# A change to a kernel

A Trainium2 kernel in raw Bass for eight cores. Each change is traced through the code before it is run; then its result is given, and at the end why.

## The inputs

From the reference program:

~~~python
kernel_name = 'mk_flamingo_gated_d1_seqx_r2_7ab65c'
~~~

The reference program's inputs, by name, type and shape, before any split over the cores:

~~~text
x: float32 [4, 1024, 512]
ctx_1024: float32 [4, 2048, 512]
mask_BxS2_ik0: int32 [4, 2048]
g_xattn: float32 [1]
g_ffn: float32 [1]
L0_xattn_Wq: float32 [512, 512]
L0_xattn_bq: float32 [512]
L0_xattn_Wk: float32 [512, 512]
L0_xattn_bk: float32 [512]
L0_xattn_Wv: float32 [512, 512]
L0_xattn_bv: float32 [512]
L0_ffn_m1: float32 [512, 64]
L0_ffn_m2: float32 [64, 32, 64]
L0_ffn_mb: float32 [32, 64]
L0_ffn_w1: float32 [512, 32, 64]
L0_ffn_w2: float32 [64, 32, 512]
L0_ffn_b2: float32 [512]
~~~

## The kernel

This version passes the check below. Parts that the changes do not touch are left out, as marked.

~~~python
from collections import namedtuple
from contextlib import ExitStack
from math import prod
import concourse.bass as bass
from concourse import mybir
F32 = mybir.dt.float32
F16 = mybir.dt.float16
I32 = mybir.dt.int32
ACT = mybir.ActivationFunctionType
ALU = mybir.AluOpType
AX_X = mybir.AxisListType.X
P = 128
B, SQ, SKV, D, H = 4, 1024, 2048, 512, 16
CORES = 8
W = D // H
SCALE = float(W) ** -0.5
MASKED = 10000.0
EPS = 1e-5
D1, D2 = 32, 64
DFF = D1 * D2
DL = 64
KT = D // P
FT = DFF // P
N = 512
BANKS = 8
HG = P // W
GROUPS = H // HG
CC = SKV // N
JT = SKV // P
ST = N // P
HALF = KT // 2
LN_STEPS = 10
HI0, HI1, LO, MASK_ROW, ONE_ROW, ROWS = 0, W, 2 * W, 3 * W, 3 * W + 1, 3 * W + 2
ITEMS = HG * ST * CC
assert N * CORES == B * SQ
def item_column(h, s, c):
    return (h * ST + s) * CC + c
def chunk_items(g, c):
    return [("max", g, c, h, s) for h in range(HG) for s in range(ST)]
LEAD = 2
SETS = [(c, g, s) for c, g in ((0, 0), (0, 1), (1, 0), (1, 1), (2, 0), (3, 0), (2, 1)) for s in range(ST)]
TURN_AFTER = SETS.index((CC - 1, 0, ST - 1))
LATER = chunk_items(1, CC - 1)
# ... lines 44 to 48 left out
def carve(arena, at, shape, dt):
    size = prod(shape) * (4 if dt in (F32, I32) else 2)
    view = arena[:, at // 2:(at + size) // 2]
    if dt != F16:
        view = view.bitcast(dt)
    names = "abcd"[:len(shape)]
    sizes = dict(zip(names, shape))
    return view.rearrange(f"p ({' '.join(names)}) -> p {' '.join(names)}", **sizes)
ARENA = 91136
AT_STAGE = {1: 0, 0: 8192, 2: 16384}
AT_W = {"k": 24576, "v": 32768, "q": 40960}
AT_SPILL, AT_PAIR_H, AT_PAIR_L = 49152, 57344, 65536
AT_OUT_H, AT_MASK, AT_ONES = 73728, 86016, 90112
AT_PROBS = {(0, 0): AT_STAGE[1], (0, 1): AT_W["k"], (1, 0): AT_W["v"], (1, 1): AT_PAIR_H}
AT_SUMS = (AT_PAIR_L, AT_OUT_H)
# ... lines 64 to 90 left out
def norm_root(act, n, small, sqrt_done, step):
    act.wait_ge(step, LN_STEPS * n + 4)
    act.activation(small[:, 1, :], small[:, 0, :], ACT.Sqrt).then_inc(sqrt_done, 1)
def pair_product(pe, out, left, right, tiles=range(KT), start=True, stop=True):
    for k in tiles:
        (lh, ll), (rh, rl) = left(k), right(k)
        pe.matmul(out, lh, rh, start=start and k == tiles[0], stop=False)
        pe.matmul(out, lh, rl, start=False, stop=False)
        last = pe.matmul(out, ll, rh, start=False, stop=stop and k == tiles[-1])
    return last
def project(nc, ctx, arena, ident, banks, x, ctxT, mask, WqT, WkT, WvT, bq, bk, stacks, V, maxima, neg_max, shift, shift_loaded, w1, w2,
            w_spilled, spill_stored, g_attn, g_ffn, gate):
    K, Q = stacks
    RING = 4
    STAGES = 3
    LOADS = ["k", "c0", "x", "q", "v", "c1", "c2", "c3"]
    load_of = {name: n for n, name in enumerate(LOADS)}
    SPLITS = ["k", "c0", "q", "v", "c1", "c2", "c3"]
    split_of = {name: n for n, name in enumerate(SPLITS)}
    PAIR = {"c0": 0, "x": 1, "c1": 1, "c2": 0, "c3": 1}
    STEPS = [("K", 0, m) for m in range(GROUPS)] + [("T", 0, k) for k in range(KT)]
# ... lines 112 to 115 left out
    def number(kind, c, at):
        return STEPS.index((kind, c, at))
    SPILL_RING = 4
    SPILL_COLS = DFF // 2
    SPILLS = 2 * KT * DFF // SPILL_COLS
    SPILL_F = SPILL_COLS // D
    OUT_RING = 4
    _first = number("K", 1, 1)
    SPILL_STEPS = [_first + (len(STEPS) - _first) * i // SPILLS for i in range(SPILLS)]
    C3_PIECE = sum(n < number("V", 1, ST - 1) for n in SPILL_STEPS)
    FIRST_SET = number("V", 0, 0)
    assert FIRST_SET + len(SETS) == len(STEPS)
    TURN_STEP = FIRST_SET + TURN_AFTER + 2
    two_step = [n for n, step in enumerate(STEPS) if step[0] != "V"]
    LOS = {n: i for i, n in enumerate(two_step)}
    def sb(name, shape, dt):
        return ctx.enter_context(nc.sbuf_tensor(name, shape, dt))
    def sem(name):
        return ctx.enter_context(nc.semaphore("p_" + name))
# ... lines 135 to 138 left out
    pair_l = carve(arena, AT_PAIR_L, (2, KT, N), F16)
    out_h = carve(arena, AT_OUT_H, (3, GROUPS, N), F16)
    out_l = V[:, 3 * ST:, :].rearrange("p j d -> p (j d)").bitcast(F16).rearrange("p (i g n) -> p i g n", i=2, g=GROUPS)
    mask_spread = V[:, 2 * ST:3 * ST, :].rearrange("p j d -> p (j d)").bitcast(I32)
# ... lines 143 to 181 left out
    HIGHS, LOWS = 16 * 2 * HG, 16 * HG
    ROW_DMAS = 2 + GROUPS
    SET_AT, LOWEST = 1, -3.0e38
    def wait_loaded(eng, name, half):
        n = load_of[name]
        eng.wait_ge(loaded[n % STAGES][half], 16 * (n // STAGES + 1))
    def hi_number(name, half):
        return 2 * half + split_of[name] if name in ("k", "c0") else 2 * split_of[name] + half
    def spill_place(n):
        return part(source(("c1", "c2")[n % SPILL_RING // 2]), n % 2)
    def spill_out(n):
        pair, half = (w_pair["q"], spill_pair)[n % OUT_RING // 2], n % 2
        return pair[:, :, half * HALF:(half + 1) * HALF, :]
    def part(tensor, half):
        return tensor[:, half * HALF:(half + 1) * HALF, :]
    def source(name):
        return stage[load_of[name] % STAGES]
    def split_to(name, pairs, w):
        return pairs[:, PAIR[name]] if name[0] == "c" else w[name]
    def hi_buffer(kind, c):
        return 2 if kind == "Q" else c % 2
    def lo_buffer(kind, c):
        turn = ["K0", "Q0", "K1", "K2", "K3"].index(f"{kind}{c}")
        return turn % 2, [None, None, low_stored["K0"], low_stored["Q0"], low_stored["K1"]][turn]
    def bank_of(n):
        return banks[:, RING + n % RING if STEPS[n][0] == "T" else n % RING, :]
    def sets_of(c):
        return [i for i, item in enumerate(SETS) if item[0] == c]
    def sync(sp):
        srcs = {"k": WkT, "v": WvT, "q": WqT}
        def load(name, halves=range(2)):
            n = load_of[name]
            for half in halves:
                to = part(stage[n % STAGES], half)
                if name == "x":
                    src = x[half * HALF * P:(half + 1) * HALF * P, :].rearrange("(s p) d -> p s d", p=P)
# ... lines 218 to 221 left out
                else:
                    src = srcs[name][half * HALF * P:(half + 1) * HALF * P, :].rearrange("(k p) o -> p k o", p=P)
                sp.dma_start(to, src).then_inc(loaded[n % STAGES][half], 16)
        def store(out, kind, c):
            sp.wait_ge(lo_done, LOS[number(kind, c, GROUPS - 1)] + 1)
            hi, lo = out_h[:, hi_buffer(kind, c)], out_l[:, lo_buffer(kind, c)[0]]
            low_at, high_at = (LO, (HI0, HI1)) if kind == "K" else (HI1, (HI0, LO))
            def rows(at, src, stored):
                for h in range(HG):
                    to = out[at:at + W, h, c] if kind == "K" else out[at:at + W, :, h, :]
                    sp.dma_start(to, src[h * W:(h + 1) * W]).then_inc(stored[f"{kind}{c}"], 16)
            rows(low_at, lo, low_stored)
            for at in high_at:
                rows(at, hi, high_stored)
        for half in range(2):
            load("k", [half])
# ... lines 238 to 245 left out
        sp.dma_start(mask_spread, mask[0:CC, :].rearrange("c n -> (c n)").partition_broadcast(P)).then_inc(spread_loaded, 16)
        for n, g in enumerate((g_attn, g_ffn)):
            sp.dma_start(gate[:, 0, n:n + 1], g.partition_broadcast(P)).then_inc(gates_loaded, 16)
        sp.wait_ge(bank_filled, number("T", 0, KT - 1) + 1)
# ... lines 250 to 266 left out
    def gpsimd(pool):
# ... lines 268 to 273 left out
        def split_lo_of(name):
            for half in range(2):
                pool.wait_ge(split_hi, hi_number(name, half) + 1)
                pool.tensor_tensor(part(split_to(name, pair_l, w_l), half), part(source(name), half),
                                   part(split_to(name, pair_h, w_h), half), ALU.subtract
                                   ).then_inc(split_lo[name], 1)
        def spill_load(n):
            m = n % (SPILLS // 2)
            if n < SPILLS // 2:
                src = w1[m // 2 * P:(m // 2 + 1) * P, m % 2 * SPILL_COLS:(m % 2 + 1) * SPILL_COLS].rearrange(
                    "p (f d) -> p f d", d=D)
            else:
                src = w2[m * SPILL_F * P:(m + 1) * SPILL_F * P, :].rearrange("(f p) d -> p f d", p=P)
            pool.dma_start(spill_place(n), src).then_inc(spill_loaded[n % SPILL_RING], 16)
        def spill_split(n):
            pool.wait_ge(spill_hi, n + 1)
            to = spill_out(n)
            pool.tensor_tensor(to[:, 1], spill_place(n), to[:, 0], ALU.subtract).then_inc(spill_lo, 1)
            pool.wait_ge(spill_lo, n + 1)
            pool.dma_start(w_spilled[n].rearrange("p i (f d) -> p i f d", d=D), to).then_inc(spill_stored[n % OUT_RING], 16)
            if n + SPILL_RING < SPILLS:
                spill_load(n + SPILL_RING)
        pool.wait_ge(ln_step, LN_STEPS)
        split_lo_of("q")
        split_lo_of("v")
        for i, name in enumerate(("c1", "c2")):
            split_lo_of(name)
            pool.wait_ge(split_lo[name], 2)
            spill_load(2 * i)
            spill_load(2 * i + 1)
        for n in range(SPILLS):
            if n == C3_PIECE:
                split_lo_of("c3")
            spill_split(n)
    def scalar(act):
        def split(name, halves=range(2)):
            if name == "c1":
                act.wait_ge(bank_filled, number("Q", 0, GROUPS - 1) + 1)
            elif name == "c2":
                act.wait_ge(bank_filled, number("V", 0, ST - 1) + 1)
            elif name == "c3":
                act.wait_ge(bank_filled, number("V", 1, ST - 1) + 1)
            for half in halves:
                wait_loaded(act, name, half)
                act.activation(part(split_to(name, pair_h, w_h), half), part(source(name), half), ACT.Copy
                               ).then_inc(split_hi, 1)
        def leave(n):
            kind, c, at = STEPS[n]
            bank = bank_of(n)
            if kind == "K" and c >= 2 and at == 0:
                act.wait_ge(high_stored[f"K{c - 2}"], HIGHS)
            if kind == "K" and c >= 2:
                act.wait_ge(set_filled, 2 * (sets_of(c - 2)[-1] + 1))
            act.wait_ge(bank_filled, n + 1)
            if kind == "V":
                if c == 2:
                    act.wait_ge(spread_ready, 1)
                if c == 3:
                    act.wait_ge(low_stored["K2"], LOWS)
                    act.wait_ge(low_stored["K3"], LOWS)
                act.activation(V[:, c * ST + at, :], bank, ACT.Copy).then_inc(values_out, 1)
                return
            if kind == "K":
                ins = act.activation(out_h[:, hi_buffer(kind, c), at, :], bank, ACT.Identity, bias=bk_f[:, at:at + 1])
            elif kind == "Q":
                if at == 0:
                    act.wait_ge(bias_ready, 1)
                ins = act.activation(out_h[:, hi_buffer(kind, c), at, :], bank, ACT.Identity, bias=bq_s[:, at:at + 1])
            else:
                ins = act.activation(pair_h[:, PAIR["x"], at, :], bank, ACT.Copy)
            ins.then_inc(hi_done, 1)
        def spill_hi_of(n):
            act.wait_ge(spill_loaded[n % SPILL_RING], 16 * (n // SPILL_RING + 1))
            if n >= OUT_RING:
                act.wait_ge(spill_stored[n % OUT_RING], 16 * (n // OUT_RING))
            act.activation(spill_out(n)[:, 0], spill_place(n), ACT.Copy).then_inc(spill_hi, 1)
        act.wait_ge(ident_ready, 1)
        act.activation(warm[:], ident[:, 0:1], ACT.Sqrt)
        for half in range(2):
            split("k", [half])
            split("c0", [half])
        norm_root(act, 0, small, sqrt_done, ln_step)
        split("q")
        act.wait_ge(consts_loaded, 16 * 2)
        for n, (kind, c, at) in enumerate(STEPS):
            leave(n)
            if (kind, at) == ("T", KT - 1):
                split("v")
            if (kind, at) == ("Q", GROUPS - 1):
                split("c1")
            if (kind, c, at) == ("V", 0, ST - 1):
                split("c2")
            if (kind, c, at) == ("V", 1, ST - 1):
                split("c3")
            if (kind, c, at) == ("K", 2, 0):
                act.wait_ge(gates_loaded, 16 * 2)
                act.activation(gate[:, 1, :], gate[:, 0, :], ACT.Tanh)
            if n in SPILL_STEPS:
                spill_hi_of(SPILL_STEPS.index(n))
    def vector(dve):
        def weight_lo(name, halves=range(2)):
            for half in halves:
                dve.wait_ge(split_hi, hi_number(name, half) + 1)
                dve.tensor_tensor(part(split_to(name, pair_l, w_l), half), part(source(name), half),
                                  part(split_to(name, pair_h, w_h), half), ALU.subtract).then_inc(split_lo[name], 1)
        def leave(n):
            kind, c, at = STEPS[n]
            bank = bank_of(n)
            if kind == "V":
                return
            if kind in "KQ" and at == 0:
                before = lo_buffer(kind, c)[1]
                if before is not None:
                    dve.wait_ge(before, LOWS)
            dve.wait_ge(hi_done, LOS[n] + 1)
            if kind == "T":
                ins = dve.tensor_tensor(pair_l[:, PAIR["x"], at, :], bank, pair_h[:, PAIR["x"], at, :], ALU.subtract)
            else:
                bias = bk_f if kind == "K" else bq_s
                ins = dve.scalar_tensor_tensor(out_l[:, lo_buffer(kind, c)[0], at, :], bank, bias[:, at:at + 1],
                                               out_h[:, hi_buffer(kind, c), at, :], ALU.add, ALU.subtract)
            ins.then_inc(lo_done, 1)
        def maximum(i, h):
            c, g, s = SETS[i]
            bank, column = banks[:, RING + h, :], item_column(h, s, c)
            if h == 0 or h == HG - 1:
                dve.wait_ge(set_filled, 2 * i + (1 if h == 0 else 2))
            dve.tensor_tensor_reduce(out=bank, in0=bank, in1=mask_b[:, c * N:(c + 1) * N], scale=1.0, scalar=LOWEST,
                                     op0=ALU.add, op1=ALU.max, accum_out=maxima[:, g, column:column + 1]
                                     ).then_inc(set_free, 1)
        def first_shift():
            dve.wait_ge(pads_ready, 1)
            dve.wait_ge(set_free, HG * (TURN_AFTER + 1))
            dve.tensor_reduce(neg_max[:, 0:HG * ST], maxima[:, 0, :].rearrange("p (r c) -> p r c", c=CC),
                              AX_X, ALU.max, negate=True).then_inc(neg_max_ready, 1)
        def turn():
            dve.wait_ge(turn_filled, 1)
            dve.tensor_copy(shift[:, 0, :], banks[0:HG * ST, RING, 0:P]).then_inc(turn_left, 1)
        def norm_rows():
            rows = source("x")
            for s in range(ST):
                wait_loaded(dve, "x", s // HALF)
                last = dve.bn_stats(stats[:, s, :], rows[:, s, :])
            last.then_inc(ln_step, 1)
            norm_statistics(dve, 0, moments, stats, small, ln_step)
            norm_scale(dve, 0, small, sqrt_done, ln_step, SCALE)
            dve.wait_ge(ln_step, 9)
            for s in range(ST):
                last = dve.tensor_scalar(rows[:, s, :], rows[:, s, :], moments[:, 2, s:s + 1], small[:, 4, s:s + 1],
                                         ALU.subtract, ALU.mult)
            last.then_inc(ln_step, 1)
        for half in range(2):
            weight_lo("k", [half])
            weight_lo("c0", [half])
        norm_rows()
        dve.wait_ge(consts_loaded, 16 * 2)
        dve.tensor_scalar(bq_s[:], bq_f[:], SCALE, None, ALU.mult).then_inc(bias_ready, 1)
        for n, (kind, c, at) in enumerate(STEPS):
            if n > 0:
                leave(n - 1)
            if (kind, at) == ("Q", 1):
                dve.wait_ge(spread_loaded, 16)
                dve.tensor_scalar(mask_b[:], mask_spread, MASKED, -MASKED, ALU.mult, ALU.add).then_inc(spread_ready, 1)
            if n == FIRST_SET:
                dve.wait_ge(spread_ready, 1)
            if n == TURN_STEP - 1:
                first_shift()
            if n == TURN_STEP:
                turn()
            if n >= FIRST_SET:
                for h in range(HG):
                    maximum(n - FIRST_SET, h)
        leave(len(STEPS) - 1)
    def tensor(pe):
        def weight(name, cols):
            return lambda k: (w_h[name][:, k, cols], w_l[name][:, k, cols])
        def moving(name, cols=slice(0, N)):
            return lambda k: (pair_h[:, PAIR[name], k, cols], pair_l[:, PAIR[name], k, cols])
        def leaving(n):
            if STEPS[n][0] == "V":
                pe.wait_ge(values_out, sum(step[0] == "V" for step in STEPS[:n + 1]))
            else:
                pe.wait_ge(lo_done, LOS[n] + 1)
        def step(n):
            kind, c, at = STEPS[n]
            bank = bank_of(n)
            cols = slice(at * P, (at + 1) * P)
            if kind == "T":
                if at == 0:
                    pe.wait_ge(ident_ready, 1)
                    pe.wait_ge(ln_step, LN_STEPS)
                for s in range(ST):
                    last = pe.transpose(bank[:, s * P:(s + 1) * P], source("x")[:, s, cols], ident[:])
                last.then_inc(bank_filled, 1)
                return
            leaving(n - RING)
            if kind == "V" and (c, at) == (0, 0):
                pe.wait_ge(split_lo["v"], 2)
            left, right = {"K": (weight("k", cols), moving(f"c{c}")),
                           "V": (moving(f"c{c}", cols), weight("v", slice(0, D)))}[kind]
            for k in range(KT):
                if kind == "K" and at == 0 and k % HALF == 0:
                    pe.wait_ge(split_lo[f"c{c}"], k // HALF + 1)
                last = pair_product(pe, bank, left, right, [k], start=(k == 0), stop=(k == KT - 1))
                if k == KT - 1:
                    last.then_inc(bank_filled, 1)
                if k == 0 and n == TURN_STEP:
                    turn()
                if k == SET_AT:
                    maxima_set(n - FIRST_SET)
        def queries():
            def products(w, lo, last):
                for m in range(GROUPS):
                    n = number("Q", 0, m)
                    cols = slice(m * P, (m + 1) * P)
                    if w is w_h and not lo:
                        pe.wait_ge(lo_done, LOS[number("K", 0, m)] + 1)
                    for k in range(KT):
                        if m == 0 and w is w_h:
                            pe.wait_ge(lo_done if lo else hi_done, LOS[number("T", 0, k)] + 1)
                        x = pair_l if lo else pair_h
                        ins = pe.matmul(bank_of(n), w["q"][:, k, cols], x[:, PAIR["x"], k, :],
                                        start=(w is w_h and not lo and k == 0), stop=(last and k == KT - 1))
                    if last:
                        ins.then_inc(bank_filled, 1)
            pe.wait_ge(split_hi, hi_number("q", 1) + 1)
            products(w_h, False, False)
            pe.wait_ge(split_lo["q"], 2)
            products(w_l, False, False)
            products(w_h, True, True)
        def first_keys():
            groups = [slice(m * P, (m + 1) * P) for m in range(GROUPS)]
            def products(w, pair, half, start=False):
                for m, cols in enumerate(groups):
                    for k in range(half * HALF, (half + 1) * HALF):
                        pe.matmul(banks[:, m, :], w["k"][:, k, cols], pair[:, PAIR["c0"], k, :],
                                  start=start and k == 0, stop=False)
            pe.wait_ge(split_hi, hi_number("c0", 0) + 1)
            products(w_h, pair_h, 0, True)
            pe.wait_ge(split_lo["k"], 1)
            products(w_l, pair_h, 0)
            pe.wait_ge(split_lo["c0"], 1)
            products(w_h, pair_l, 0)
            pe.wait_ge(split_lo["k"], 2)
            pe.wait_ge(split_lo["c0"], 2)
            for m, cols in enumerate(groups):
                pair_product(pe, banks[:, m, :], weight("k", cols), moving("c0"), range(HALF, KT), start=False
                             ).then_inc(bank_filled, 1)
        def maxima_set(i):
            c, g, s = SETS[i]
            pe.wait_ge(hi_done, LOS[number("K", c, g)] + 1)
            if c == 0 and s == 0:
                pe.wait_ge(hi_done, LOS[number("Q", 0, g)] + 1)
            if i == TURN_STEP - FIRST_SET:
                pe.wait_ge(turn_left, 1)
            for h in range(HG):
                if i > 0 and h == 0:
                    pe.wait_ge(set_free, HG * i - 1)
                if i > 0 and h == HG - 1:
                    pe.wait_ge(set_free, HG * i)
                rows = slice(h * W, (h + 1) * W)
                last = pe.matmul(banks[:, RING + h, :], out_h[rows, hi_buffer("Q", 0), g, s * P:(s + 1) * P],
                                 out_h[rows, hi_buffer("K", c), g, :], start=True, stop=True)
                if h >= HG - 2:
                    last.then_inc(set_filled, 1)
        def turn():
            pe.wait_ge(neg_max_ready, 1)
            pe.wait_ge(set_free, HG * (TURN_STEP - FIRST_SET - 1) + 1)
            pe.transpose(banks[:, RING, 0:P], neg_max[:], ident[:]).then_inc(turn_filled, 1)
        first_keys()
        for n in range(number("T", 0, 0), number("Q", 0, 0)):
            step(n)
        queries()
        for n in range(FIRST_SET, len(STEPS)):
            step(n)
    return Stage(sync, gpsimd, scalar, vector, tensor, {
        "bank_filled": bank_filled, "steps": len(STEPS), "values_out": values_out, "set_free": set_free,
        "rows_stored": rows_stored, "rows": 16 * ROW_DMAS, "high_stored": high_stored, "highs": HIGHS,
        "low_stored": low_stored, "lows": LOWS, "c3_split": split_lo["c3"]})
def attend(nc, ctx, arena, before, ident, banks, x, bv, stacks, V, maxima, neg_max, shift, shift_loaded, w_spilled, spill_stored,
           x_f, heads, den, gate, w1_h, w1_l, w2_h, w2_l, m1, m2, mb, m1_f, m1_h, m1_l, m2_f, m2_1, m2_2, m1_ready, m2_ready, bias_ready):
    K, Q = stacks
    PAIRS = JT // 2
    UNITS = GROUPS * PAIRS
    QUADS = UNITS // 2
    QUADS_OF = PAIRS // 2
    SCORES = 2 * HG
    SCORE_RING, SLOT_RING, SUM_BANK, O_BANK, DEN_BANK = 3, 2, 5, 6, 7
    SLOT_BANK = SCORE_RING
    LAST_RING = SCORE_RING + 1
    LAST_SCORE = SCORES * PAIRS * (GROUPS - 1)
    assert LAST_SCORE % SCORE_RING == 0
    SPREAD = PAIRS * (GROUPS - 1) - 1
    EVEN = len(LATER) - 1
    items_of = [list(range(EVEN * u // SPREAD, EVEN * (u + 1) // SPREAD)) if u < SPREAD else [] for u in range(UNITS)]
    items_of[SPREAD] = [EVEN]
    SHARE_AT, VALUES_AT = (2, 5), 2
    TURN_AT = HG
    ZERO_AT, HI_AT = UNITS - 7, UNITS - 4
    RESIDUAL_AT = (3, 5, 7, 9)
    M1_AT = (12, 8)
    BIAS_HI, BIAS_LO = 0, W
    def score_bank(n):
        return n % SCORE_RING if n < LAST_SCORE else (n - LAST_SCORE) % LAST_RING
    def sums_before(quad):
        return 3 * quad - (quad == QUADS)
    def pool_heads(g):
        return HG - 1 if g < GROUPS - 1 else HG // 2
    def sum_banks(g):
        return banks[:, SUM_BANK + 1 - (HG - pool_heads(g)):SUM_BANK + 1, :]
    def sb(name, shape, dt):
        return ctx.enter_context(nc.sbuf_tensor(name, shape, dt))
    def sem(name):
        return ctx.enter_context(nc.semaphore("a_" + name))
    probs = {at: carve(arena, AT_PROBS[at], (HG, N), F32) for at in AT_PROBS}
    quad_sum = [carve(arena, at, (HG, N), F32) for at in AT_SUMS]
    selector = carve(arena, AT_ONES, (GROUPS, W), F32)
    bv_f = carve(arena, AT_MASK + 2048, (D,), F32)
    mb_f = sb("mb_f", [P, DFF // P], F32)
    mb_h = sb("mb_h", [P, 2, DFF // P], F16)
    warm = sb("warm", [P, 1], F32)
    m1_loaded = sem("m1_loaded")
    m2_loaded = sem("m2_loaded")
    mb_loaded = sem("mb_loaded")
    mb_hi = sem("mb_hi")
    mb_lo = sem("mb_lo")
    m1_hi = sem("m1_hi")
    m2_zeros = sem("m2_zeros")
    m2_hi = sem("m2_hi")
    zeros_ready = sem("selector_zeros")
    selector_ready = sem("selector_ready")
    x_loaded = sem("x_loaded")
    bv_loaded = sem("bv_loaded")
    bv_scaled = sem("bv_scaled")
    slot_filled = sem("slot_filled")
    slot_free = sem("slot_free")
    neg_max_ready = sem("neg_max_ready")
    scores_ready = sem("scores_ready")
    exp_done = sem("exp_done")
    pv_done = sem("pv_done")
    pool_summed = sem("pool_summed")
    dve_summed = sem("dve_summed")
    sum_copied = sem("sum_copied")
    den_done = sem("den_done")
    den_copied = sem("den_copied")
    o_copied = sem("o_copied")
    w_loaded = sem("w_loaded")
    def slot_of(entry):
        return LATER.index(entry)
    def sync(sp):
        def load_shift(g):
            sp.wait_ge(slot_free, slot_of(("turn", g)) + 1)
            sp.dma_start(Q[ONE_ROW:ONE_ROW + 1, g].rearrange("o h t -> o (h t)"), shift[:, g, :]).then_inc(shift_loaded, 16)
        def load_weight(to, part, w, groups_done):
            if groups_done > 0:
                sp.wait_ge(exp_done, SCORES * PAIRS * groups_done)
            pieces, _, _, cols = w_spilled.shape
            to = to.rearrange("p k (m f) c -> p (k m) f c", f=cols // N)
            for f in range(cols // N):
                src = w_spilled[w * pieces // 2:(w + 1) * pieces // 2, :, part, f * N:(f + 1) * N]
                sp.dma_start(to[:, :, f, :], src.rearrange("n p c -> p n c")).then_inc(w_loaded, 16)
        sp.dma_start(mb_f[:], mb.rearrange("o (p c) -> (o p) c", p=P)).then_inc(mb_loaded, 16)
        sp.wait_ge(before["rows_stored"], before["rows"])
        sp.wait_ge(before["set_free"], HG * len(SETS))
        for name in ("Q0", "K3"):
            sp.wait_ge(before["high_stored"][name], before["highs"])
        sp.dma_start(bv_f[:], bv.partition_broadcast(P)).then_inc(bv_loaded, 16)
        for stored in spill_stored:
            sp.wait_ge(stored, 16 * w_spilled.shape[0] // len(spill_stored))
        sp.dma_start(x_f[:], x.rearrange("(s p) d -> p s d", p=P)).then_inc(x_loaded, 16)
        for at in (0, DL):
            sp.dma_start(m1_f[:, :, at:at + DL], m1.rearrange("(k p) l -> p k l", p=P)).then_inc(m1_loaded, 16)
        load_weight(w1_l, 1, 0, 0)
        load_shift(1)
        load_weight(w1_h, 0, 0, 1)
        load_shift(2)
        load_weight(w2_h, 0, 1, 2)
        load_shift(3)
        sp.wait_ge(exp_done, SCORES * PAIRS * (GROUPS - 1))
        for at in (0, DL):
            sp.dma_start(m2_f[at:at + DL, :], m2).then_inc(m2_loaded, 16)
        sp.wait_ge(m2_zeros, 1)
        sp.wait_ge(mb_lo, 1)
        for i, at in enumerate((BIAS_HI, BIAS_LO)):
            sp.dma_start(m2_2[at:at + 1, :], mb_h[:, i, :]).then_inc(bias_ready, 16)
        load_weight(w2_l, 1, 1, 3)
        sp.wait_ge(w_loaded, 16 * 8)
        sp.wait_ge(bias_ready, 16 * 2)
    def gpsimd(pool):
        pool.wait_ge(before["bank_filled"], before["steps"])
        pool.wait_ge(before["set_free"], HG * len(SETS))
        for name in ("K2", "K3"):
            pool.wait_ge(before["high_stored"][name], before["highs"])
        for quad in range(QUADS):
            total, own = quad_sum[quad % 2], pool_heads(quad // QUADS_OF)
            if quad >= 2:
                pool.wait_ge(den_done, quad - 1)
            pool.wait_ge(exp_done, SCORES * (2 * quad + 1))
            pool.tensor_tensor(total[:, 0:own], probs[0, 0][:, 0:own], probs[0, 1][:, 0:own], ALU.add
                               ).then_inc(pool_summed, 1)
            pool.wait_ge(exp_done, SCORES * (2 * quad + 1) + HG)
            pool.wait_ge(pool_summed, 3 * quad + 1)
            pool.tensor_tensor(total[:, 0:own], total[:, 0:own], probs[1, 0][:, 0:own], ALU.add
                               ).then_inc(pool_summed, 1)
            if quad < QUADS - 1:
                pool.wait_ge(exp_done, SCORES * (2 * quad + 2))
                pool.wait_ge(pool_summed, 3 * quad + 2)
                pool.tensor_tensor(total[:, 0:own], total[:, 0:own], probs[1, 1][:, 0:own], ALU.add
                                   ).then_inc(pool_summed, 1)
            if quad == RESIDUAL_AT[0] - 1:
                pool.wait_ge(bv_loaded, 16)
                pool.tensor_scalar(bv_f[:], bv_f[:], gate[:, 1, 0:1], None, ALU.mult).then_inc(bv_scaled, 1)
            if quad in RESIDUAL_AT:
                pool.wait_ge(x_loaded, 16)
                pool.wait_ge(bv_scaled, 1)
                rows = x_f[:, RESIDUAL_AT.index(quad), :]
                pool.tensor_tensor(rows, rows, bv_f[:], ALU.add)
            if quad == M1_AT[1]:
                pool.wait_ge(m1_hi, 1)
                pool.tensor_tensor(m1_l[:], m1_f[:], m1_h[:], ALU.subtract).then_inc(m1_ready, 1)
        pool.wait_ge(exp_done, SCORES * UNITS)
        pool.wait_ge(pool_summed, 3 * QUADS - 1)
        pool.wait_ge(m2_loaded, 16 * 2)
        pool.wait_ge(m2_hi, 1)
        rows = slice(DL, 2 * DL)
        by_n = lambda t: t[rows, :].rearrange("p (q n) -> p q n", n=N)
        pool.tensor_tensor(m2_1[rows], by_n(m2_f), by_n(m2_2), ALU.subtract).then_inc(m2_ready, 1)
    def scalar(act):
        def copy_o(g):
            act.wait_ge(pv_done, 2 * PAIRS * (g + 1))
            act.activation(heads[:, g, :], banks[:, O_BANK, :], ACT.Copy).then_inc(o_copied, 1)
        act.wait_ge(before["c3_split"], 2)
        for u in range(UNITS):
            quad = u // 2
            for q in range(SCORES):
                jj, h = divmod(q, HG)
                if h == 0 and u >= 2:
                    act.wait_ge(pv_done, 2 * (u - 2) + jj + 1)
                    act.wait_ge(pool_summed, 3 * (quad - 1) + (2 + jj if u % 2 else 1))
                    act.wait_ge(dve_summed, 2 * (u - 2) + jj + 1)
                act.wait_ge(scores_ready, SCORES * u + q + 1)
                act.activation(probs[u % 2, jj][:, h, :], banks[:, score_bank(SCORES * u + q), :], ACT.Exp
                               ).then_inc(exp_done, 1)
            if u == PAIRS:
                for stored in spill_stored:
                    act.wait_ge(stored, 16 * w_spilled.shape[0] // len(spill_stored))
            if u % PAIRS == 0 and u > 0:
                copy_o(u // PAIRS - 1)
# ... lines 722 to 733 left out
    def vector(dve):
        def slot(n):
            kind, g = LATER[n][:2]
            bank = banks[:, SLOT_BANK + n % SLOT_RING, :]
            dve.wait_ge(slot_filled, n + 1)
            if kind == "turn":
                dve.tensor_copy(shift[:, g, :], bank[0:HG * ST, 0:P]).then_inc(slot_free, 1)
                return
            _, _, c, h, s = LATER[n]
            column = item_column(h, s, c)
            dve.tensor_reduce(maxima[:, g, column:column + 1], bank, AX_X, ALU.max).then_inc(slot_free, 1)
            if LATER[n] == chunk_items(g, CC - 1)[-1]:
                dve.wait_ge(slot_free, n + 1)
                dve.tensor_reduce(neg_max[:, 0:HG * ST], maxima[:, g, :].rearrange("p (r c) -> p r c", c=CC),
                                  AX_X, ALU.max, negate=True).then_inc(neg_max_ready, 1)
        def add(u, jj):
            g, p = divmod(u, PAIRS)
            total, terms = sum_banks(g), probs[u % 2, jj][:, pool_heads(g):HG, :]
            dve.wait_ge(exp_done, SCORES * u + HG * (jj + 1))
            if p == 0 and jj == 0:
                if g > 0:
                    dve.wait_ge(sum_copied, g)
                dve.tensor_copy(total, terms).then_inc(dve_summed, 1)
                return
            dve.wait_ge(dve_summed, 2 * u + jj)
            dve.tensor_tensor(total, total, terms, ALU.add).then_inc(dve_summed, 1)
        def copy_sum(g):
            dve.wait_ge(dve_summed, 2 * PAIRS * (g + 1) - (g == GROUPS - 1))
            if g > 0:
                dve.wait_ge(den_done, QUADS_OF * g)
            dve.tensor_copy(quad_sum[g % 2][:, pool_heads(g):HG, :], sum_banks(g)).then_inc(sum_copied, 1)
        dve.wait_ge(before["rows_stored"], before["rows"])
        dve.memset(selector[:], 0.0).then_inc(zeros_ready, 1)
        dve.wait_ge(zeros_ready, 1)
        for g in range(GROUPS):
            dve.memset(selector[:, g, g:g + 1], 1.0).then_inc(selector_ready, 1)
        for u in range(UNITS):
            todo = items_of[u]
            shares = [min(at, len(todo) // 2 if jj == 0 else len(todo)) for jj, at in enumerate(SHARE_AT)]
            for at in range(len(todo) + 1):
                for jj in range(2):
# ... lines 775 to 790 left out
    def tensor(pe):
        def stacked(name):
            pe.wait_ge(before["high_stored"][name], before["highs"])
            pe.wait_ge(before["low_stored"][name], before["lows"])
        def by_columns(bank, left, right):
            for at in range(0, P, W):
                last = pe.matmul(bank[at:at + W], left(slice(at, at + W)), right, start=True, stop=True)
            return last
        def slot(n):
            kind, g = LATER[n][:2]
            bank = banks[:, SLOT_BANK + n % SLOT_RING, :]
            if n >= SLOT_RING:
                pe.wait_ge(slot_free, n - SLOT_RING + 1)
# ... lines 804 to 807 left out
            if kind == "turn":
                pe.wait_ge(neg_max_ready, g)
                pe.transpose(bank[:, 0:P], neg_max[:], ident[:]).then_inc(slot_filled, 1)
                return
            _, _, c, h, s = LATER[n]
            by_columns(bank, lambda cols: Q[0:ONE_ROW, g, h, s * P + cols.start:s * P + cols.stop], K[0:ONE_ROW, h, c, g, :]
                       ).then_inc(slot_filled, 1)
        def scores(u, q):
# ... lines 816 to 818 left out
            if n == 0:
                pe.wait_ge(before["rows_stored"], before["rows"])
                stacked("Q0")
            if g == 0 and q == 0 and j % ST == 0:
# ... lines 823 to 836 left out
        def values(u, jj):
            g, p = divmod(u, PAIRS)
            pe.wait_ge(exp_done, SCORES * u + HG * (jj + 1))
            if u == 0 and jj == 0:
                pe.wait_ge(before["values_out"], JT)
                pe.wait_ge(before["set_free"], HG * len(SETS))
            if p == 0 and jj == 0 and g > 0:
                pe.wait_ge(o_copied, g)
            for h in range(HG):
                last = pe.matmul(banks[h * W:(h + 1) * W, O_BANK, :], V[:, 2 * p + jj, g * P + h * W:g * P + (h + 1) * W],
                                 probs[u % 2, jj][:, h, :], start=(p == 0 and jj == 0), stop=(p == PAIRS - 1 and jj == 1))
            last.then_inc(pv_done, 1)
        def sum_keys(g, terms, heads_of, start, stop):
            for h in heads_of:
                last = pe.matmul(banks[h * W:(h + 1) * W, DEN_BANK, :], selector[:, g, :], terms[:, h, :],
                                 start=start, stop=stop)
            return last
        def denominators(quad):
            g = quad // QUADS_OF
            if quad == 0:
                pe.wait_ge(selector_ready, GROUPS)
            pe.wait_ge(pool_summed, sums_before(quad + 1))
            last = sum_keys(g, quad_sum[quad % 2], range(pool_heads(g)), quad == 0, False)
            if quad % QUADS_OF == QUADS_OF - 1:
                pe.wait_ge(sum_copied, g + 1)
                last = sum_keys(g, quad_sum[g % 2], range(pool_heads(g), HG), g == 0, False)
            last.then_inc(den_done, 1)
# ... lines 864 to 878 left out
        values(UNITS - 1, 1)
        sum_keys(GROUPS - 1, probs[1, 1], range(HG), False, True).then_inc(den_done, 1)
    return Stage(sync, gpsimd, scalar, vector, tensor, {
        "den_done": den_done, "sums": QUADS + 1, "den_copied": den_copied, "o_copied": o_copied, "w_loaded": w_loaded,
        "pv_done": pv_done, "values": 2 * UNITS, "pool_summed": pool_summed, "pool_sums": 3 * QUADS - 1, "sum_copied": sum_copied})
def ffn(nc, ctx, arena, before, ident, banks, stacks, V, x_f, heads, den, gate, m1_h, m1_l, m2_1, m2_2, m1_ready, m2_ready, bias_ready, b2,
        w1_h, w1_l, w2_h, w2_l, out):
    QT = DFF // N
    ITEMS = ST * QT
    GB = N // D2
    RT = N // P
    AT_XT, AT_LR, PREPS = 0, 1, 2
    PREP_BANK, Y_BANK = 7, 6
    MIDS, MID_BANK, BEHIND = 4, 2, 3
    TURN_BANK = MID_BANK
    TURNS, LAST = 4, ITEMS - 1
    DEN_BANK, WARM_TURNS, SPLIT_TURNS = [0] + [5] * (ST - 1), 32, 5
    ROWS_BANK = [PREP_BANK, 1]
    STEPS = 9
    HEADS_BANK = [PREP_BANK, 4] + [PREP_BANK] * (ST - 2)
    def sb(name, shape, dt):
        return ctx.enter_context(nc.sbuf_tensor(name, shape, dt))
    def sem(name):
        return ctx.enter_context(nc.semaphore("f_" + name))
# ... lines 903 to 905 left out
    K, Q = stacks
# ... lines 907 to 953 left out
    def part(tensor, half):
        return tensor[:, half * HALF:(half + 1) * HALF]
    def prep_number(s, kind):
        return PREPS * s + kind + 1
# ... lines 958 to 960 left out
        def store(s):
            sp.wait_ge(result_ready, s + 1)
            sp.dma_start(out[s * P:(s + 1) * P, :], result[:, s % 2, :]).then_inc(result_stored[s % 2], 16)
# ... lines 964 to 973 left out
    def gpsimd(pool):
        pool.wait_ge(m2_ready, 2)
        pool.wait_ge(b2_loaded, 16)
        pool.tensor_scalar(b2_g[:], b2_f[:], gate[:, 1, 1:2], None, ALU.mult).then_inc(b2_ready, 1)
        pool.wait_ge(b2_ready, 1)
        for s in range(ST):
            pool.wait_ge(w2_done, QT * s + 1)
            pool.wait_ge(ln_step, STEPS * (s + 1))
            pool.tensor_tensor(x1[:, s, :], x1[:, s, :], b2_g[:], ALU.add).then_inc(biased, 1)
    def scalar(act):
        def root(s):
            act.wait_ge(ln_step, STEPS * s + 3)
            act.activation(small[:, 3, s:s + 1], small[:, 2, s:s + 1], ACT.Sqrt, bias=eps[:]).then_inc(sqrt_done, 1)
        def xT_hi(s):
            act.wait_ge(prep_filled, prep_number(s, AT_XT) + 1)
            act.activation(xT_h[:, :, s * P:(s + 1) * P], banks[:, PREP_BANK, :].rearrange("p (k t) -> p k t", t=P), ACT.Copy
                           ).then_inc(prep_hi, 1)
        def first_hi():
            for half in range(2):
                act.wait_ge(prep_filled, half + 1)
                act.activation(part(xT_h, half)[:, :, 0:P], banks[:, ROWS_BANK[half], 0:HALF * P].rearrange("p (k t) -> p k t", t=P),
                               ACT.Copy).then_inc(prep_hi, 1)
        def lr_hi(s):
            act.wait_ge(prep_filled, prep_number(s, AT_LR) + 1)
            act.activation(lr_h[:, s * P:(s + 1) * P], banks[:, PREP_BANK, 0:P], ACT.Copy).then_inc(prep_hi, 1)
        def high(u):
            act.wait_ge(act_done, u + 1)
            if u >= 2:
                act.wait_ge(turned[(u - 2) % TURNS], 16 * ((u - 2) // TURNS + 1))
            act.activation(act_pair[:, u % 2, 0], act_f[:, u % 2, :], ACT.Relu).then_inc(high_done, 1)
        def high_last():
            act.wait_ge(last_turned, 1)
            act.wait_ge(w2_done, LAST - TURNS + 1)
            act.activation(aT[:, LAST % TURNS, 0:RT].rearrange("p f t -> p (f t)"), banks[:, TURN_BANK, :], ACT.Relu
                           ).then_inc(last_high, 1)
# ... lines 1009 to 1012 left out
        for u in range(ITEMS):
            s, q = divmod(u, QT)
            if u < LAST:
                high(u)
            if u == 0:
                root(1)
# ... lines 1019 to 1029 left out
    def vector(dve):
        def preset():
            dve.wait_ge(before["pv_done"], before["values"] - 3)
            dve.wait_ge(before["pool_summed"], before["pool_sums"])
            dve.memset(eps[:], EPS).then_inc(eps_ready, 1)
            dve.memset(lr_l[:], 1.0).then_inc(zeros_ready, 1)
            dve.memset(goes_on[:], 2.0).then_inc(zeros_ready, 1)
            dve.wait_ge(zeros_ready, 2)
            dve.memset(goes_on[:].rearrange("p (g d) -> p g d", d=D2)[:, :, 0:1], 0.0).then_inc(zeros_ready, 1)
        def denominators(tiles):
            dve.wait_ge(den_turned, tiles[-1] + 1)
            cols = slice(tiles[0] * H, (tiles[-1] + 1) * H)
            dve.reciprocal(scale[:, cols], banks[:, DEN_BANK[tiles[0]], cols]).then_inc(inverted, len(tiles))
        def scaled_heads(s):
            bank = banks[:, HEADS_BANK[s], :]
            dve.wait_ge(heads_turned, s + 1)
            dve.wait_ge(inverted, s + 1)
            dve.tensor_tensor(xn[:, s, :].rearrange("p (h w) -> p h w", w=W), bank.rearrange("p (h w) -> p h w", w=W),
                              scale[:, s * H:(s + 1) * H].unsqueeze(2).to_broadcast([P, H, W]), ALU.mult).then_inc(heads_left, 1)
        def residual(s):
            dve.wait_ge(heads_left, s + 1)
            dve.scalar_tensor_tensor(x1[:, s, :], xn[:, s, :], gate[:, 1, 0:1], x_f[:, s, :], ALU.mult, ALU.add).then_inc(x1_done, 1)
            dve.wait_ge(x1_done, s + 1)
            dve.bn_stats(stats[:, s, :], x1[:, s, :]).then_inc(ln_step, 1)
        def statistics(s):
            even_mean, even_sq, odd_mean, odd_sq = (stats[:, s, k:k + 1] for k in (1, 2, 4, 5))
            gap, sq, var, var_eps = (small[:, k, s:s + 1] for k in (0, 1, 2, 6))
            dve.wait_ge(ln_step, STEPS * s + 1)
            dve.tensor_scalar(gap, even_mean, odd_mean, 0.5, ALU.subtract, ALU.mult)
            dve.tensor_scalar(moments[:, 2, s:s + 1], even_mean, odd_mean, 0.5, ALU.add, ALU.mult)
            dve.tensor_scalar(sq, even_sq, odd_sq, 1.0 / D, ALU.add, ALU.mult).then_inc(ln_step, 1)
            dve.wait_ge(ln_step, STEPS * s + 2)
            dve.scalar_tensor_tensor(var, gap, gap, sq, ALU.mult, ALU.add).then_inc(ln_step, 1)
            dve.wait_ge(ln_step, STEPS * s + 3)
            dve.tensor_scalar(var_eps, var, EPS, None, ALU.add).then_inc(ln_step, 1)
# ... lines 1065 to 1076 left out
        def xT_lo(s):
            dve.wait_ge(prep_hi, prep_number(s, AT_XT) + 1)
            dve.tensor_tensor(xT_l[:, :, s * P:(s + 1) * P], banks[:, PREP_BANK, :].rearrange("p (k t) -> p k t", t=P),
                              xT_h[:, :, s * P:(s + 1) * P], ALU.subtract).then_inc(prep_free, 1)
        def first_lo():
            for half in range(2):
                dve.wait_ge(prep_hi, half + 1)
                dve.tensor_tensor(part(xT_l, half)[:, :, 0:P], banks[:, ROWS_BANK[half], 0:HALF * P].rearrange("p (k t) -> p k t", t=P),
                                  part(xT_h, half)[:, :, 0:P], ALU.subtract).then_inc(prep_free, 1)
        def lr_lo(s):
            dve.wait_ge(prep_hi, prep_number(s, AT_LR) + 1)
            rows = slice(DL, 2 * DL)
            dve.tensor_tensor(lr_l[rows, s * P:(s + 1) * P], banks[rows, PREP_BANK, 0:P], lr_h[rows, s * P:(s + 1) * P],
                              ALU.subtract).then_inc(prep_free, 1)
        def low(u):
            dve.wait_ge(high_done, u + 1)
            dve.scalar_tensor_tensor(act_pair[:, u % 2, 1], act_f[:, u % 2, :], 0.0, act_pair[:, u % 2, 0],
                                     ALU.max, ALU.subtract).then_inc(low_done, 1)
        def low_last():
            dve.wait_ge(last_high, 1)
            dve.scalar_tensor_tensor(aT[:, LAST % TURNS, RT:].rearrange("p f t -> p (f t)"), banks[:, TURN_BANK, :], 0.0,
                                     aT[:, LAST % TURNS, 0:RT].rearrange("p f t -> p (f t)"), ALU.max, ALU.subtract
                                     ).then_inc(last_low, 1)
        def finish(u):
            if u < 0 or u % QT != QT - 1:
                return
            s = u // QT
            dve.wait_ge(w2_done, u + 1)
            dve.wait_ge(biased, s + 1)
            if s >= 2:
                dve.wait_ge(result_stored[s % 2], 16 * (s // 2))
            dve.scalar_tensor_tensor(result[:, s % 2, :], banks[:, Y_BANK, :], gate[:, 1, 1:2], x1[:, s, :],
                                     ALU.mult, ALU.add).then_inc(result_ready, 1)
# ... lines 1110 to 1121 left out
        def activations(u):
            dve.wait_ge(mid_filled, u + 2)
            dve.wait_ge(count_done, u + 1)
            dve.scalar_tensor_tensor(act_f[:, u % 2, :], count[:, u % 2, :], 1.0, banks[:, MID_BANK + u % MIDS, :],
                                     ALU.is_equal, ALU.mult).then_inc(act_done, 1)
# ... lines 1127 to 1139 left out
        for u in range(ITEMS):
# ... lines 1141 to 1148 left out
            if u == 0:
                low(u)
                norm(1)
            if u + 1 < ITEMS:
# ... lines 1153 to 1155 left out
            if 0 < u < LAST:
                low(u)
            finish(u - BEHIND)
            if 0 < s < ST - 1:
# ... lines 1160 to 1170 left out
    def tensor(pe):
        bank = banks[:, PREP_BANK, :]
        def turn_den(s):
            pe.matmul(banks[:, DEN_BANK[s], s * H:(s + 1) * H], den[:, s * P:(s + 1) * P],
                      ident[:].rearrange("p (h w) -> p w h", w=W)[:, 0:GROUPS, :], start=True, stop=True
                      ).then_inc(den_turned, 1)
        def turn_heads(s):
            if s > 1:
                pe.wait_ge(prep_free, prep_number(s, 0))
            for g in range(GROUPS):
                last = pe.transpose(banks[:, HEADS_BANK[s], g * P:(g + 1) * P], heads[:, g, s * P:(s + 1) * P], ident[:])
            last.then_inc(heads_turned, 1)
        def turn_rows(s):
            pe.wait_ge(heads_left, s + 1)
            if s > 0:
                pe.wait_ge(prep_free, prep_number(s, AT_XT))
            pe.wait_ge(ln_step, STEPS * (s + 1))
            for k in range(KT):
                to = banks[:, ROWS_BANK[k // HALF], k % HALF * P:(k % HALF + 1) * P] if s == 0 else bank[:, k * P:(k + 1) * P]
                last = pe.transpose(to, xn[:, s, k * P:(k + 1) * P], ident[:])
                if k == KT - 1 or (s == 0 and k == HALF - 1):
                    last.then_inc(prep_filled, 1)
        def controller(s):
            rows = slice(s * P, (s + 1) * P)
            for half in range(2):
                pe.wait_ge(prep_free, half + 1 if s == 0 else prep_number(s, AT_LR))
                last = pair_product(pe, bank[:, 0:P], lambda k: (m1_h[:, k, :], m1_l[:, k, :]),
                                    lambda k: (xT_h[:, k, rows], xT_l[:, k, rows]), range(half * HALF, (half + 1) * HALF),
                                    start=half == 0, stop=half == 1)
            last.then_inc(prep_filled, 1)
        def logits(u):
            s, q = divmod(u, QT)
            rows, cols = slice(s * P, (s + 1) * P), slice(q * N, (q + 1) * N)
            if q == 0:
                pe.wait_ge(prep_free, prep_number(s, AT_LR) + 1)
            if u >= 2:
                pe.wait_ge(is_peak_done, u - 1)
            pe.matmul(banks[:, u % 2, :], lr_h[:, rows], m2_1[:, q, :], start=True, stop=False)
            pe.matmul(banks[:, u % 2, :], lr_l[:, rows], m2_2[:, cols], start=False, stop=True).then_inc(logits_filled, 1)
        def first(u, tiles=range(KT)):
            s, q = divmod(u, QT)
            rows = slice(s * P, (s + 1) * P)
            if u >= MIDS and tiles[0] == 0:
                pe.wait_ge(act_done, u - MIDS + 1)
            if u == HEADS_BANK[1] - MID_BANK:
                pe.wait_ge(heads_left, 2)
            pair_product(pe, banks[:, MID_BANK + u % MIDS, :], lambda k: (xT_h[:, k, rows], xT_l[:, k, rows]),
                         lambda k: (w1_h[:, k, q, :], w1_l[:, k, q, :]), tiles, start=(tiles[0] == 0), stop=(tiles[-1] == KT - 1)
                         ).then_inc(mid_filled, 1)
        def turn_last():
            pe.wait_ge(act_done, LAST + 1)
            for a in range(RT):
                last = pe.transpose(banks[:, TURN_BANK, a * P:(a + 1) * P], act_f[:, LAST % 2, a * P:(a + 1) * P], ident[:])
            last.then_inc(last_turned, 1)
        def second(u):
# ... lines 1226 to 1232 left out
            if q == 0 and s > 0:
                pe.wait_ge(result_ready, s)
            pair_product(pe, banks[:, Y_BANK, :], lambda a: (aT[:, u % TURNS, a, :], aT[:, u % TURNS, RT + a, :]),
                         lambda a: (w2_h[:, q, a, :], w2_l[:, q, a, :]), range(RT),
                         start=(q == 0), stop=(q == QT - 1)).then_inc(w2_done, 1)
# ... lines 1238 to 1281 left out
def build(nc, x, ctxT, mask, g_attn, g_ffn, WqT, bq, WkT, bk, WvT, bv, m1, m2, mb, w1, w2, b2, out):
    with ExitStack() as ctx:
        def sb(name, shape, dt):
            return ctx.enter_context(nc.sbuf_tensor(name, shape, dt))
        ident = sb("ident", [P, P], F32)
        banks = ctx.enter_context(nc.psum_tensor("banks", [P, BANKS, N], F32))
        shift_loaded = ctx.enter_context(nc.semaphore("shift_loaded"))
        K = sb("K_stack", [P, HG, CC, GROUPS, N], F16)
        Q = sb("Q_stack", [P, GROUPS, HG, N], F16)
        V = sb("V", [P, JT, D], F32)
# ... lines 1292 to 1294 left out
        w_spilled = nc.dram_tensor("w_spilled", (2 * KT * 2, P, 2, DFF // 2), F16).ap()
        spill_stored = [ctx.enter_context(nc.semaphore(f"spill_stored{i}")) for i in range(4)]
        gate = sb("gate", [P, 2, 2], F32)
        arena = sb("arena", [P, ARENA // 2], F16)
# ... lines 1299 to 1309 left out
        m1_ready, m2_ready, bias_ready = (ctx.enter_context(nc.semaphore(name)) for name in ("m1_ready", "m2_ready", "bias_ready"))
# ... lines 1311 to 1319 left out
            def _(sp):
                projected.sync(sp)
                attended.sync(sp)
                fed.sync(sp)
            @block.gpsimd
            def _(pool):
                projected.gpsimd(pool)
                attended.gpsimd(pool)
                fed.gpsimd(pool)
            @block.scalar
            def _(act):
                projected.scalar(act)
                attended.scalar(act)
                fed.scalar(act)
            @block.vector
            def _(dve):
                projected.vector(dve)
                attended.vector(dve)
                fed.vector(dve)
            @block.tensor
            def _(pe):
                projected.tensor(pe)
                attended.tensor(pe)
                fed.tensor(pe)
def kernel(x, ctx_1024, mask_BxS2_ik0, g_xattn, g_ffn, L0_xattn_Wq, L0_xattn_bq, L0_xattn_Wk, L0_xattn_bk,
# ... lines 1345 to 1366 left out
    order = ["x", "ctxT", "mask", "g_attn", "g_ffn", "WqT", "bq", "WkT", "bk", "WvT", "bv", "m1", "m2", "mb", "w1", "w2", "b2"]
    rows = a(x).reshape(CORES, N, D)
    ctxT = a(ctx_1024).transpose(0, 2, 1)
    masks = a(mask_BxS2_ik0)[:, None, :].repeat(H, axis=1).reshape(B, H * CC, N)
    per_core = []
    for core in range(CORES):
        own = {"x": rows[core], "ctxT": ctxT[core * B // CORES], "mask": masks[core * B // CORES], **shared}
        per_core.append({f"in_{name}": _np.ascontiguousarray(own[name]) for name in order})
    nc = _bacc.Bacc("TRN2", target_bir_lowering=False, num_devices=1)
    args = [nc.dram_tensor(f"in_{name}", per_core[0][f"in_{name}"].shape, _mybir.dt.from_np(per_core[0][f"in_{name}"].dtype),
                           kind="ExternalInput").ap() for name in order]
    out = nc.dram_tensor("out_x", (N, D), _mybir.dt.float32, kind="ExternalOutput").ap()
# ... lines 1379 to 1382 left out
~~~

## The check

Each version is built for the chip and then run in the instruction-level simulator with its race detector on. The run must end, and the outputs must be finite and agree with the reference within bounds. A version can fail by a data race, a semaphore race, a deadlock, NaN or inf, wrong values, a read of memory that it has not written, or a refusal by the build. The simulator fills memory that was never written with NaN and refuses most reads of bytes that still belong to an earlier tile.

## Change 1, to the kernel above

~~~diff
--- before.py
+++ after.py
@@ -474,7 +474,11 @@
             for k in range(KT):
                 if kind == "K" and at == 0 and k % HALF == 0:
                     pe.wait_ge(split_lo[f"c{c}"], k // HALF + 1)
-                last = pair_product(pe, bank, left, right, [k], start=(k == 0), stop=(k == KT - 1))
+                (w_high, w_low), (high, low) = left(k), right(k)
+                for i, (w, to) in enumerate(((w_high, high), (w_low, high), (w_high, low))):
+                    for col in range(0, P, W):
+                        last = pe.matmul(bank[col:col + W], w[:, col:col + W], to, start=(k == 0 and i == 0),
+                                         stop=(k == KT - 1 and i == 2))
                 if k == KT - 1:
                     last.then_inc(bank_filled, 1)
                 if k == 0 and n == TURN_STEP:
@@ -532,8 +536,10 @@
                 if i > 0 and h == HG - 1:
                     pe.wait_ge(set_free, HG * i)
                 rows = slice(h * W, (h + 1) * W)
-                last = pe.matmul(banks[:, RING + h, :], out_h[rows, hi_buffer("Q", 0), g, s * P:(s + 1) * P],
-                                 out_h[rows, hi_buffer("K", c), g, :], start=True, stop=True)
+                for at in range(0, P, W):
+                    last = pe.matmul(banks[at:at + W, RING + h, :],
+                                     out_h[rows, hi_buffer("Q", 0), g, s * P + at:s * P + at + W],
+                                     out_h[rows, hi_buffer("K", c), g, :], start=True, stop=True)
                 if h >= HG - 2:
                     last.then_inc(set_filled, 1)
         def turn():
~~~

### Trace

1. Hunk 1, in projection `step(n)`: each `pair_product` call over one k becomes twelve matmuls, three operand pairs times four 32-column slices. They write `bank[col:col+W]` in banks 0 to 3, and `bank_filled` is still incremented on `last`. Hunk 2, in `maxima_set`: one matmul per head becomes four, writing `banks[at:at+W, RING + h, :]` in banks 4 to 7. `set_filled` is still incremented for h = 2 and 3.

2. Are the hunk 1 shapes legal? For K, `w_high` is `w_h["k"][:, k, cols]`, [128,128]; sliced it is [128,32], and the moving operand is [128,512]. For V, `moving(f"c{c}", cols)` gives [128,128] and `weight("v", slice(0, D))` gives [128,512]. The output is [32,512] fp32, exactly one 2 KiB bank, starting at partition 0, 32, 64 or 96. The output start picks the column tile, and these starts are allowed ones.

3. Are all products still there? `pair_product` issues lh·rh, lh·rl, ll·rh. The new tuple issues high·high, low·high, high·low: the same three in another order. Only fp32 summation order moves, a rounding effect.

4. Can the start of one slice wipe another slice's sum? At k=0, i=0 the starts go to col 0, 32, 64, 96. The Trainium skill's PSUM page says that a first matmul clears the bits of its bank only on the quadrants it writes. Col 32 therefore leaves partitions 0-31 alone. For i=1, 2 and k=1..3, start is False and each quadrant adds. Stop falls at k=3, i=2 on all four. The sums are complete.

5. Does one increment cover the other slices? At k=3, `last` is i=2, col=96. The Trainium skill's TensorE page states that matmuls end in program order, tiles included, so a single increment on the last one is sound. `act.wait_ge(bank_filled, n + 1)` thus sees all four quadrants written. One increment per step remains, so the thresholds hold.

6. Do new local names hide anything? `i`, `w`, `high`, `low`, `to` and `col` are local to `step`. The call still reads `maxima_set(n - FIRST_SET)`, not `i`, and `turn()` takes no argument. In `maxima_set`, `at` is new, while `i` remains the parameter. `(c, at)` in `step` is not overwritten.

7. Hunk 2 operands: for h=3, at=96, `rows` is 96:128 and the stationary columns are s*128+96 to s*128+128, so [32,32]. The moving operand is [32,512] and the output partitions 96-127 of bank 7. For s=3 the columns end at 512, within N. Query row s*128+at+j lands on partition at+j, as before, so `maxima` keeps its layout. Contraction stays at 32 rows of one head.

8. Do different row tiles write one bank? Head h uses row tile 32h and bank 4+h only; its four matmuls share that row tile and differ in column tile, in disjoint quadrants. The interleaved full-row products go to banks 0-3. The turn transpose into bank 4 is full-row; it comes after the previous set's head 0 was released, through `set_free >= HG * (TURN_STEP - FIRST_SET - 1) + 1`, and the next set follows `turn_left`. No overlap between row tiles appears.

9. Are the set waits still enough? Set 0 has no free wait, but the T transposes used banks 4-7; queries waits for `lo_done` of each T step before its last products, ahead on the same queue. For i=1, h=0 waits `set_free >= 3` and h=3 waits for 4; with i=27 these are 107 and 108. Each wait precedes the `at` loop, so all four slices follow it. Repeating the wait block was avoided, since it sits outside the inner loop.

10. Reader side: h=2's increment is on at=96, after every slice of h=0, 1, 2. DVE waits for 2i+1 before h=0 and 2i+2 before h=3. Counts are two per set, 56 over 28 sets, matching ACT's `2 * (sets_of(c - 2)[-1] + 1)` guard before `out_h` is overwritten. That guard includes the last reading slice of h=3.

11. Does DVE's in-place write of the whole bank meet unwritten partitions? The four slices cover 0-127, all with `start=True`, so no part of the bank is stale. `stop=True` closes each.

12. Buffer reuse of the stationary and moving pairs: ACT splits c1 to c3 after `bank_filled` values that now arrive with the final slice. The operands are therefore no longer being read.

13. Weighing: no fault was met. The riskiest access is the partial-bank accumulation per quadrant in hunk 1, closed by the quadrant-wise clear and in-order completion onto `last.then_inc(bank_filled, 1)`. A small remainder is the changed rounding of K and V. The forecast is a pass.

Verdict before the run: it passes the check (chance of passing: 91 in 100).

### Result

The version passed the check. It also gave the right result on a Trainium2 chip.

## Why change 1 passed

A near version failed with a data race:

~~~text
RaceCondition: Single-core race (core 0)
READ(arena) without proper synchronization with prior op WRITE(arena) which is Pool instruction #15, but this READ is only synchronized with Pool instructions through #14.
Prior Instruction I-266 :  PL TensorTensor wait:S[p_split_hi]>=10 out=[dt.float16@arena_set+35840:[[45568, 128], [1, 1024]]] in=[dt.float32@arena_set+5120:[[22784, 128], [1, 1024]], dt.float16@arena_set+31744:[[45568, 128], [1, 1024]]] op=AluOpType.subtract  update:S[p_split_lo_c1]++1
[cut]
~~~

From that version to this one:

~~~diff
--- before.py
+++ after.py
@@ -477,6 +477,6 @@
                 (w_high, w_low), (high, low) = left(k), right(k)
                 for i, (w, to) in enumerate(((w_high, high), (w_low, high), (w_high, low))):
-                    for at in range(0, P, W):
-                        last = pe.matmul(bank[at:at + W], w[:, at:at + W], to, start=(k == 0 and i == 0),
+                    for col in range(0, P, W):
+                        last = pe.matmul(bank[col:col + W], w[:, col:col + W], to, start=(k == 0 and i == 0),
                                          stop=(k == KT - 1 and i == 2))
                 if k == KT - 1:
~~~

Hunk 1 puts a column loop inside a function that already holds `kind, c, at = STEPS[n]`. The risk is in the guard on the next trip, `if kind == "K" and at == 0 and k % HALF == 0:`. With `at` as the loop name, k = 0 leaves `at` at 96. At k = 2 the guard is then false and `pe.wait_ge(split_lo[f"c{c}"], k // HALF + 1)`, a wait for 2, is never emitted.

The near run shows this. Its Pool subtract waits for `S[p_split_hi]>=10`, which is `hi_number("c1", 1) + 1`, and increments `p_split_lo_c1`, so it writes half 1 of the low part of c1. The reader was synchronized only through Pool #14; the printed text does not name the reader, but the matmul on the low part at k = 2 fits, since it reads half 1 without the dropped wait.

The loop name `col` keeps `at` at 0 for the first K step of chunks c1 to c3 (chunk c0 goes through `first_keys()`), so both waits, for 1 and for 2, are emitted. The rule comes from the code: a Python loop target rebinds a name that later trips still read. The split products themselves hold by two rules of the Trainium skill: the first matmul clears only the quadrants it writes, and matmuls end in program order. The version also gave the right result on the chip.

The trace in hindsight. Step 6 decided it: "`(c, at)` in `step` is not overwritten". It did not spell out that the guard reads `at` again at k = 2. Step 12 is false for one buffer: "ACT splits c1 to c3 after `bank_filled` values that now arrive with the final slice". The split of c1 waits for `number("Q", 0, GROUPS - 1) + 1`, and that increment is issued in `queries()`, which the change leaves alone; only the waits for c2 and c3 follow changed matmuls. The counts in steps 9 and 10 (107, 108, 56) recount correctly. The result settles the doubt about rounding in steps 3 and 13, within the check's bounds. Step 12, that the operands are no longer read, also rests on the order of `STEPS`, most of which is in left-out lines.

To carry over. When an inner Python loop is added to a function that emits instructions, check whether its variable rebinds a name that a guard around a wait reads on a later trip, and list the waits emitted at each trip.
